# A change to a kernel

A Trainium2 kernel in raw Bass. Each change is traced through the code before it is run; then its result is given, and at the end why.

## The inputs

The reference program's inputs, by name, type and shape:

~~~text
x: float32 [16, 128, 256]
ctx_2048: float32 [16, 128, 256]
L0_attn_w_qkv: float32 [6144, 256]
L0_attn_w_o: float32 [256, 2048]
L0_xattn_Wq: float32 [128, 128]
L0_xattn_bq: float32 [128]
L0_xattn_Wk: float32 [128, 128]
L0_xattn_bk: float32 [128]
L0_xattn_Wv: float32 [128, 128]
L0_xattn_bv: float32 [128]
L0_xattn_Wo: float32 [128, 128]
L0_xattn_bo: float32 [128]
L0_ffn_gate_w: float32 [8, 256]
L0_ffn_shared_gate_w: float32 [1, 256]
L0_ffn_shared_gate_up_w: float32 [1408, 256]
L0_ffn_shared_down_w: float32 [256, 704]
L0_ffn_w13: float32 [8, 352, 256]
L0_ffn_w2: float32 [8, 256, 176]
L1_attn_Ws: float32 [256, 32]
L1_attn_Wa: float32 [256, 32]
L1_attn_Wo: float32 [256, 256]
L1_attn_bo: float32 [256]
L1_xattn_w: float32 [256]
L1_xattn_u: float32 [256]
L1_ffn_norm_w: float32 [256]
L1_ffn_gate_w: float32 [16, 256]
L1_ffn_gate_b: float32 [16]
L1_ffn_w1: float32 [16, 512, 256]
L1_ffn_b1: float32 [16, 512]
L1_ffn_w2: float32 [16, 256, 256]
L1_ffn_b2: float32 [16, 256]
~~~

## The kernel

This version passes the check below. Parts that the changes do not touch are left out, as marked.

~~~python
from contextlib import ExitStack
import concourse.bass as bass
import numpy as np
from concourse import mybir
F32 = mybir.dt.float32
BF16 = mybir.dt.bfloat16
F32R = mybir.dt.float32r
ALU = mybir.AluOpType
ACT = mybir.ActivationFunctionType
AX = mybir.AxisListType
P = 128
B = 16
D = 256
KC = D // P
H = 16
HD = 128
G = 4
HG = H // G
GW = HG * HD
# ... lines 20 to 31 left out
def reached(eng, sem, count):
    if not isinstance(count, int) or count > 0:
        eng.wait_ge(sem, count)
class Room:
    def __init__(self, nc, stack, prefix, banks, early=None):
        self.nc, self.stack, self.prefix, self.banks = nc, stack, prefix, list(banks)
        self.early = early or {}
        self.taken = []
    def sb(self, name, shape, dt=F32):
        return self.stack.enter_context(self.nc.sbuf_tensor(f"{self.prefix}_{name}", shape, dt))
    def ps(self, shape):
        bank = self.banks.pop(0)[:]
        return bank if len(shape) == 2 else bank.rearrange("p (a b) -> p a b", a=shape[1])
    def sem(self, name):
        self.taken.append(self.nc.alloc_semaphore(name=f"{self.prefix}_{name}"))
        return self.taken[-1]
    def sems(self, names):
        return [self.sem(n) for n in names.split()]
    def close(self):
        with self.nc.Block() as block:
            @block.gpsimd
            def _(pool):
                self.nc.clear_and_free_semaphores(self.taken)
class RowNorm:
    def __init__(self, nc, room, X, eps):
        self.nc, self.X, self.eps, self.in_loop = nc, X, eps, True
        self.row = room.sb("row", [P, D])
        self.moments = room.sb("moments", [P, 6])
        self.all_moments = room.sb("all_moments", [P, B, 6])
        self.stats = room.sb("stats", [P, B, 2])
        self.root = room.sb("root", [P, B])
        self.rstd = room.sb("rstd", [P, B])
        self.row_ready, self.kept, self.bn_ready, self.moments_ready = room.sems(
            "row_ready row_kept bn_ready moments_ready")
        self.stats_ready, self.root_ready, self.rstd_ready, self.normed = room.sems(
            "stats_ready root_ready rstd_ready normed")
    def put(self, dve, b):
        nc = self.nc
        dve.wait_ge(self.row_ready, b + 1)
        nc.vector.tensor_scalar(self.X[:, bass.ds(b * D, D)], self.row[:], 0.0, None,
                                ALU.add).then_inc(self.kept, 1)
        nc.vector.bn_stats(self.moments[:], self.row[:]).then_inc(self.bn_ready, 1)
        dve.wait_ge(self.bn_ready, b + 1)
        nc.vector.tensor_scalar(self.all_moments[:, bass.ds(b, 1), :].rearrange("p b s -> p (b s)"),
                                self.moments[:], 0.0, None, ALU.add).then_inc(self.moments_ready, 1)
# ... lines 77 to 85 stand in the diff
                                  bias=self.eps[:]).then_inc(self.root_ready, 1)
    def vector_part(self, dve):
        nc = self.nc
        dve.wait_ge(self.moments_ready, B)
        for b in range(B):
            nc.vector.bn_aggr(self.stats[:, b], self.all_moments[:, b]).then_inc(self.stats_ready, 1)
        dve.wait_ge(self.root_ready, 1)
        nc.vector.reciprocal(self.rstd[:], self.root[:]).then_inc(self.rstd_ready, 1)
        dve.wait_ge(self.rstd_ready, 1)
        if self.in_loop:
            dve.wait_ge(self.kept, B)
        for b in range(B):
            row = self.X[:, b * D:(b + 1) * D]
            nc.vector.tensor_scalar(row, row, self.stats[:, b, 0:1], self.rstd[:, b:b + 1],
                                    ALU.subtract, ALU.mult).then_inc(self.normed, 1)
def split_product(nc, out, stationary, moving, start, stop):
    (s_hi, s_lo), (m_hi, m_lo) = stationary, moving
    nc.tensor.matmul(out, s_hi, m_hi, start=start, stop=False)
    nc.tensor.matmul(out, s_hi, m_lo, start=False, stop=False)
    return nc.tensor.matmul(out, s_lo, m_hi, start=False, stop=stop)
def self_attention(nc, room, A, X, ident, eps):
    wqkv_hi, wqkv_lo = (room.sb(f"wqkv_{n}", [P, KC, G, 3, GW], F32R) for n in ("hi", "lo"))
    NW, SLOTS, PIECE = KC * G, 2, 3 * GW
    staged = [room.early["ctx"][:, n * PIECE:(n + 1) * PIECE] for n in range(SLOTS)]
    WO_PIECES = 4
    HP = H // WO_PIECES
    wo_hi, wo_lo = (room.sb(f"wo_{n}", [P, H, D], F32R) for n in ("hi", "lo"))
    cos = room.sb("cos", [P, HD])
    sin = room.sb("sin", [P, HD])
    mask = room.sb("mask", [P, P])
    xin = room.sb("xin", [P, D])
    xT_hi, xT_lo = (room.sb(f"xT_{n}", [P, KC, P], F32R) for n in ("hi", "lo"))
    t1 = room.sb("t1", [P, 2, GW])
    t2 = room.sb("t2", [P, 2, GW])
    qk = room.sb("qk", [P, 2, GW])
    qkT = room.sb("qkT", [P, 2, GW])
    v = room.sb("v", [P, G, GW])
    s = room.sb("s", [P, HG, P])
    p = room.sb("p", [P, HG, P])
    negmax = room.sb("negmax", [P, HG])
    total = room.sb("total", [P, HG])
    inverse = room.sb("inverse", [P, HG])
    pT = room.sb("pT", [P, HG, P])
    oT_hi, oT_lo = (room.sb(f"oT_{n}", [P, HG, P], F32R) for n in ("hi", "lo"))
    norm = RowNorm(nc, room, X, eps)
    qkv_ps = [room.ps([P, GW]) for n in ("q_ps", "k_ps", "v_ps")]
    turn_ps = room.ps([P, GW])
    y_ps = room.ps([P, GW])
    s_ps = room.ps([P, HG, P])
    pT_ps = room.ps([P, HG, P])
    o_ps = room.ps([P, HG, P])
    x_loaded, table_loaded, early_loaded = room.sems("x_loaded table_loaded early_loaded")
    w_loaded = [room.sem(f"w_loaded{n}") for n in range(SLOTS)]
    xin_ready, xT_done, xT_copied = room.sems("xin_ready xT_done xT_copied")
    made = room.sems("q_made k_made v_made")
    taken = room.sems("q_taken k_taken v_taken")
    rotated = room.sems("q_rotated k_rotated")
    turned = room.sems("q_turned k_turned")
    copied = room.sems("qT_copied kT_copied")
    xT_split, oT_split, w_hi, w_split = room.sems("xT_split oT_split w_hi w_split")
    s_made, s_taken, s_max, max_ready, e_ready = room.sems("s_made s_taken s_max max_ready e_ready")
    inv_ready, p_ready, pT_made, pT_copied = room.sems("inv_ready p_ready pT_made pT_copied")
    o_made, oT_copied, wo_done = room.sems("o_made oT_copied wo_done")
    SCALE = float(1.0 / np.sqrt(HD))
    U = B * G
    def sequences(eng, unit, tail):
        for g in range(G):
            unit(0, g)
        with eng.Fori(1, B - 1) as b:
            for g in range(G):
                unit(b, g)
        for n in range(G + tail):
            unit(B - 1 + n // G, n % G)
    PIECES = [range(0, 2), range(2, 4), range(4, 6), range(6, NW + WO_PIECES)]
    def piece(wqkv, wo, n):
        if n < NW:
            return wqkv[:, n % KC, n // KC].rearrange("p i e -> p (i e)"), staged[n % SLOTS]
        at = (n - NW) * HP
        return wo[:, at:at + HP].rearrange("p h d -> p (h d)"), staged[n % SLOTS][:, 0:HP * D]
    def live(b, g, back=0):
        return not isinstance(b, int) or 0 <= b * G + g - back < B * G
    def has_next(b):
        return not isinstance(b, int) or b + 1 < B
    with nc.Block() as block:
        @block.sync
        def _(sp):
            sp.dma_start(X[:, 0:D], A["x"][:, 0, :]).then_inc(x_loaded, 16)
            for n in range(NW + WO_PIECES):
                g, c = n // KC, n % KC
                reached(sp, w_split, n - SLOTS + 1)
                if n < NW:
                    sp.dma_start(staged[n % SLOTS], A["wqkv"][:, c, g].rearrange("p i e -> p (i e)")).then_inc(
                        w_loaded[n % SLOTS], 16)
                else:
                    at = (n - NW) * HP
                    sp.dma_start(staged[n % SLOTS][:, 0:HP * D],
                                 A["wo"][:, at:at + HP].rearrange("p h d -> p (h d)")).then_inc(w_loaded[n % SLOTS], 16)
            sp.wait_ge(w_split, NW + WO_PIECES)
            load(sp, A, EARLY, room.early, early_loaded)
            sp.wait_ge(early_loaded, 16 * len(EARLY))
        @block.gpsimd
        def _(pool):
            def unit(b, g):
                u = b * G + g
                for i in range(2):
                    pool.wait_ge(taken[i], u + 1)
                    reached(pool, turned[i], u)
                    nc.gpsimd.tensor_tensor(qk[:, i], t1[:, i], t2[:, i],
                                            ALU.add).then_inc(rotated[i], 1)
                if g == 0 and has_next(b):
                    pool.wait_ge(xT_done, b + 1)
                    nc.gpsimd.tensor_copy(xin[:], X[:, bass.ds((b + 1) * D, D)]).then_inc(xin_ready, 1)
            pool.wait_ge(x_loaded, 16)
            nc.gpsimd.tensor_copy(xin[:], X[:, 0:D]).then_inc(xin_ready, 1)
            pool.wait_ge(table_loaded, 64)
            sequences(pool, unit, 0)
        @block.scalar
        def _(act):
            act.dma_start(cos[:], A["cos"]).then_inc(table_loaded, 16)
            act.dma_start(sin[:], A["sin"]).then_inc(table_loaded, 16)
            act.dma_start(mask[:], A["mask"]).then_inc(table_loaded, 16)
            act.dma_start(X[:, D:B * D].rearrange("p (b d) -> p b d", b=B - 1),
                          A["x"][:, 1:B, :]).then_inc(table_loaded, 16)
            def split_weights(pieces):
                for n in pieces:
                    act.wait_ge(w_loaded[n % SLOTS], 16 * (n // SLOTS + 1))
                    hi, raw = piece(wqkv_hi, wo_hi, n)
                    nc.scalar.copy(hi, raw).then_inc(w_hi, 1)
            def copy_xT(b):
                act.wait_ge(xT_done, b + 1)
# ... lines 216 to 221 stand in the diff
                        reached(act, s_made, u - 1)
                        nc.scalar.copy(qkT[:, i], turn_ps[:]).then_inc(copied[i], 1)
                if live(b, g, 2):
                    act.wait_ge(pT_made, u - 1)
                    reached(act, o_made, u - 2)
                    nc.scalar.copy(pT[:], pT_ps[:]).then_inc(pT_copied, 1)
                if live(b, g):
                    act.wait_ge(made[2], u + 1)
                    reached(act, o_made, u - 3)
                    nc.scalar.copy(v[:, g], qkv_ps[2][:]).then_inc(taken[2], 1)
                    if g == G - 1 and has_next(b):
                        copy_xT(b + 1)
                if live(b, g, 2):
                    act.wait_ge(o_made, u - 1)
                    reached(act, wo_done, u - 2)
                    nc.scalar.copy(oT_hi[:], o_ps[:]).then_inc(oT_copied, 1)
                if live(b, g, 1):
                    act.wait_ge(max_ready, u)
                    reached(act, pT_made, u - 1)
                    for h in range(HG):
# ... lines 242 to 249 stand in the diff
            norm.scalar_part(act)
        @block.tensor
        def _(pe):
            def turn(i, b, g):
                u = b * G + g
                pe.wait_ge(rotated[i], u)
                if i == 0:
                    reached(pe, copied[1], u - 1)
                    if g == 0 and has_next(b - 1 if isinstance(b, int) else b):
                        pe.wait_ge(xT_split, b + 1)
                else:
                    pe.wait_ge(copied[0], u)
                for h in range(HG):
                    m = nc.tensor.transpose(turn_ps[:, h * HD:(h + 1) * HD],
                                            qk[:, i, h * HD:(h + 1) * HD], ident[:])
                m.then_inc(turned[i], 1)
            def project(i, b, g):
                u = b * G + g
                reached(pe, taken[i], u)
                if i == 0:
                    if g == 0:
                        pe.wait_ge(xT_split, b + 1)
                    if isinstance(b, int) and b == 0:
                        pe.wait_ge(w_split, (g + 1) * KC)
                for c in range(KC):
                    m = split_product(nc, qkv_ps[i][:], (xT_hi[:, c], xT_lo[:, c]),
                                      (wqkv_hi[:, c, g, i], wqkv_lo[:, c, g, i]), c == 0, c == KC - 1)
                m.then_inc(made[i], 1)
            def turn_x(b):
                pe.wait_ge(xin_ready, b + 1)
                for c in range(KC):
                    m = nc.tensor.transpose(turn_ps[:, c * P:(c + 1) * P], xin[:, c * P:(c + 1) * P], ident[:])
                m.then_inc(xT_done, 1)
            def project_heads(b, g):
                u, gh = b * G + g, (g - 3) % G
                pe.wait_ge(oT_split, u - 2)
                if isinstance(b, int) and u == 3:
                    pe.wait_ge(w_split, NW + WO_PIECES)
                if gh == 0:
                    reached(pe, norm.row_ready, (b if g == 3 else b - 1))
                for h in range(HG):
                    at = gh * HG + h
                    m = split_product(nc, y_ps[:, 0:D], (oT_hi[:, h], oT_lo[:, h]), (wo_hi[:, at], wo_lo[:, at]),
                                      at == 0, at == H - 1)
                m.then_inc(wo_done, 1)
            def unit(b, g):
                u = b * G + g
# ... lines 297 to 312 left out
                if live(b, g):
                    project(2, b, g)
                    if g == G - 1 and has_next(b):
# ... lines 316 to 324 left out
                if live(b, g, 2):
                    pe.wait_ge(pT_copied, u - 1)
                    reached(pe, oT_split, u - 2)
                    for h in range(HG):
                        m = nc.tensor.matmul(o_ps[:, h], v[:, (g - 2) % G, h * HD:(h + 1) * HD],
                                             pT[:, h], start=True, stop=True)
                    m.then_inc(o_made, 1)
            turn_x(0)
            sequences(pe, unit, 3)
        @block.vector
        def _(dve):
            half = HD // 2
            def rotate(i, b, g):
                u = b * G + g
                src = qkv_ps[i][:].rearrange("p (h e) -> p h e", h=HG)
                a = t1[:, i].rearrange("p (h e) -> p h e", h=HG)
                c = t2[:, i].rearrange("p (h e) -> p h e", h=HG)
                dve.wait_ge(made[i], u + 1)
                reached(dve, rotated[i], u)
                nc.vector.tensor_tensor(a, src, cos[:, None, :].to_broadcast([P, HG, HD]), ALU.mult)
                nc.vector.tensor_tensor(c[:, :, 0:half], src[:, :, half:HD],
                                        sin[:, None, 0:half].to_broadcast([P, HG, half]), ALU.mult)
                nc.vector.tensor_tensor(c[:, :, half:HD], src[:, :, 0:half],
                                        sin[:, None, half:HD].to_broadcast([P, HG, half]),
                                        ALU.mult).then_inc(taken[i], 1)
            def split_weights(pieces):
                for n in pieces:
                    dve.wait_ge(w_hi, n + 1)
                    lo, raw = piece(wqkv_lo, wo_lo, n)
                    hi, _ = piece(wqkv_hi, wo_hi, n)
                    nc.vector.tensor_tensor(lo, raw, hi.bitcast(F32), ALU.subtract).then_inc(w_split, 1)
            def split_xT(b):
                dve.wait_ge(xT_copied, b + 1)
                nc.vector.tensor_tensor(xT_lo[:].rearrange("p c t -> p (c t)"), turn_ps[:, 0:D],
                                        xT_hi[:].rearrange("p c t -> p (c t)").bitcast(F32),
                                        ALU.subtract).then_inc(xT_split, 1)
            def unit(b, g):
                u = b * G + g
                if live(b, g, 3):
                    dve.wait_ge(oT_copied, u - 2)
                    nc.vector.tensor_tensor(oT_lo[:], o_ps[:], oT_hi[:].bitcast(F32), ALU.subtract).then_inc(oT_split, 1)
                if live(b, g, 2):
                    dve.wait_ge(e_ready, u - 1)
                    nc.vector.reciprocal(inverse[:], total[:]).then_inc(inv_ready, 1)
                    dve.wait_ge(inv_ready, u - 1)
                    nc.vector.tensor_tensor(p[:], p[:], inverse[:, :, None].to_broadcast([P, HG, P]),
                                            ALU.mult).then_inc(p_ready, 1)
# ... lines 372 to 377 stand in the diff
                                            ALU.add).then_inc(norm.row_ready, 1)
                    norm.put(dve, b - 1)
                if g == G - 1 and live(b, g) and has_next(b):
                    split_xT(b + 1)
                if live(b, g, 1):
                    dve.wait_ge(s_made, u)
                    reached(dve, e_ready, u - 1)
                    nc.vector.scalar_tensor_tensor(s[:], s_ps[:], SCALE,
                                                   mask[:, None, :].to_broadcast([P, HG, P]),
# ... lines 387 to 394 stand in the diff
            sequences(dve, unit, 3)
            norm.vector_part(dve)
def cross_attention(nc, room, A, X, ident, eps):
    FD = 8
    RUNS = ((0, 3, 0), (3, 2, 1), (5, 1, 2))
    SHIFT = FD * 6
    NPAR = 2
    VW = 32
    SCALE = float(1.0 / np.sqrt(P))
    N_STACK = 2 * len(RUNS)
    R = 4
    up, down = room.early["up"], room.early["down"]
    spread = nc.dram_tensor("spread", [R, 6, P, D], BF16, kind="Internal").ap()
    ctx = room.early["ctx"]
    w = room.early["xw"]
    bias = room.early["xbias"]
    bq = room.sb("bq", [P, 1])
    full = room.sb("full", [P, 2, D])
    rest = room.sb("rest", [P, 2, D])
    part = room.sb("part", [P, 3, 2, D], BF16)
    cin = [room.sb(f"cin{j}", [P, D]) for j in range(2)]
    QS = [room.sb(f"QS{j}", [P, H, D], BF16) for j in range(R)]
    KS = [room.sb(f"KS{j}", [P, H, D], BF16) for j in range(R)]
    zero = room.sb("zero", [NPAR, H * D], BF16)
    V = [room.sb(f"V{j}", [P, KC, H, VW]) for j in range(R)]
    negmax = room.sb("negmax", [P, KC, H])
    high = room.sb("high", [P, KC, H], BF16)
    pair = room.sb("pair", [P, KC, NPAR, H])
    shift = room.sb("shift", [NPAR * H, D], BF16)
    pr = [room.sb(f"pr{j}", [P, KC, D]) for j in range(4)]
    oT = room.sb("oT", [P, 4, D])
    inverse = room.sb("inverse", [P, KC, H])
    o = room.sb("o", [P, KC, H, FD])
    onT = room.sb("onT", [P, D])
    norm = RowNorm(nc, room, X, eps)
    a_ps = room.ps([P, KC, D])
    b_ps = room.ps([P, KC, D])
    m_ps = [room.ps([P, KC, D]) for j in range(2)]
    s_ps = [room.ps([P, KC, D]) for j in range(2)]
    o_ps = [room.ps([P, KC, D]) for j in range(2)]
    cin_ready, next_loaded, early_loaded = room.sems("cin_ready next_loaded early_loaded")
    zero_ready, v_cleared, parts_out, zeroed, stacked, shifted = room.sems(
        "zero_ready v_cleared parts_out zeroed stacked shifted")
    cleared = [room.sem(f"cleared{j}") for j in range(R)]
# ... lines 439 to 453 left out
    def exists(b):
        return not isinstance(b, int) or 0 <= b < B
    with nc.Block() as block:
        @block.sync
        def _(sp):
            def stack(b, j):
# ... lines 460 to 463 left out
                if isinstance(b, int) and b < R:
# ... lines 465 to 490 left out
        def _(pool):
# ... lines 492 to 497 left out
            def work(r, j):
                if isinstance(r, int) and r < R - 1:
# ... lines 500 to 510 left out
        def _(act):
# ... lines 512 to 523 left out
            def work(r, j):
                for h in range(H):
# ... lines 526 to 547 left out
                    if h == 13 and exists(r):
                        act.wait_ge(v_made, r + 1)
                        if isinstance(r, int) and r < R - 1:
# ... lines 551 to 559 left out
            norm.scalar_part(act)
        @block.tensor
        def _(pe):
# ... lines 563 to 578 left out
            def work(r, j):
                i = (j - 2) % R
                for h in range(H):
# ... lines 582 to 602 left out
                    if h == 3 and exists(r - 3):
# ... lines 604 to 606 left out
                        elif r > B:
                            pe.wait_ge(onT_copied, r - 3)
                            pe.wait_ge(norm.row_ready, r - 3)
# ... lines 610 to 637 left out
                    if h == 12 and exists(r):
                        reached(pe, norm.row_ready, r - 2)
# ... lines 640 to 653 left out
        def _(dve):
# ... lines 655 to 664 left out
            def work(r, j):
                for g in range(H):
# ... lines 667 to 674 left out
                    if g == 10 and exists(r - 3):
                        dve.wait_ge(y_made, r - 2)
                        nc.vector.scalar_tensor_tensor(norm.row[:], b_ps[:, 0], bias[:, 3:4],
                                                       X[:, bass.ds((r - 3) * D, D)], ALU.add,
                                                       ALU.add).then_inc(norm.row_ready, 1)
                        norm.put(dve, r - 3)
                    if isinstance(r, int) and r == 0 and g in (0, 5, 10):
# ... lines 682 to 695 left out
            norm.vector_part(dve)
def ffn(nc, room, A, X, ident, eps):
    E, W, SW = 8, 176, 704
    GROUPS = [(e * W, W, e) for e in range(E)] + [(E * W + at, min(256, SW - at), E) for at in range(0, SW, 256)]
    NG = len(GROUPS)
# ... lines 701 to 731 left out
    norm = RowNorm(nc, room, X, eps)
# ... lines 733 to 753 left out
    def exists(b):
        return not isinstance(b, int) or 0 <= b < B
# ... lines 756 to 761 left out
    with nc.Block() as block:
        @block.gpsimd
        def _(pool):
# ... lines 765 to 767 left out
            def work(r, j):
                if exists(r + 1):
                    copy(r + 1)
                if isinstance(r, int) and r == 0:
# ... lines 772 to 777 left out
        def _(act):
# ... lines 779 to 783 left out
            def split_weights(k):
                nc.scalar.copy(up_hi[:, :, columns(k)], up[:, :, columns(k)]).then_inc(w_hi, 1)
# ... lines 786 to 789 left out
            def work(r, j):
                for k in range(NG):
# ... lines 792 to 807 left out
                    if isinstance(r, int) and r == 0:
                        if k + AHEAD < NG:
                            split_weights(k + AHEAD)
# ... lines 811 to 813 left out
            for k in range(AHEAD):
                split_weights(k)
            router_exp(0)
            rounds(act, work)
            norm.scalar_part(act)
        @block.tensor
        def _(pe):
# ... lines 821 to 831 left out
            def down(b, k):
                pe.wait_ge(hT_split, b * NB + k + 1)
                if k == 0:
                    reached(pe, norm.row_ready, b)
# ... lines 836 to 839 left out
            def work(r, j):
                for k in range(NG):
                    if exists(r):
# ... lines 843 to 846 left out
                        if isinstance(r, int) and r == 0:
# ... lines 848 to 866 left out
                    if k == NG - 1 and isinstance(r, int) and r == 0:
# ... lines 868 to 876 left out
        def _(dve):
# ... lines 878 to 910 left out
            def split_weights(k):
                dve.wait_ge(w_hi, k + 1)
                nc.vector.tensor_tensor(up_lo[:, :, columns(k)], up[:, :, columns(k)],
                                        up_hi[:, :, columns(k)].bitcast(F32), ALU.subtract).then_inc(w_split, 1)
            def work(r, j):
                for k in range(NG):
# ... lines 917 to 939 left out
                    if isinstance(r, int) and r == 0 and k + AHEAD < NG:
                        split_weights(k + AHEAD)
                    if k == 8 and exists(r - 1):
                        dve.wait_ge(down_done, r * NB)
                        nc.vector.tensor_tensor(norm.row[:], X[:, bass.ds((r - 1) * D, D)], y_ps[:, 0:D],
                                                ALU.add).then_inc(norm.row_ready, 1)
                        norm.put(dve, r - 1)
# ... lines 947 to 950 left out
            for k in range(AHEAD):
                split_weights(k)
# ... lines 953 to 955 left out
            norm.vector_part(dve)
def low_rank_attention(nc, room, A, X, ident, eps):
# ... lines 958 to 972 left out
    norm = RowNorm(nc, room, X, eps)
# ... lines 974 to 995 left out
    def exists(b):
        return not isinstance(b, int) or 0 <= b < B
    with nc.Block() as block:
# ... lines 999 to 1003 left out
        def _(pool):
            def work(r, j):
                if exists(r):
                    reached(pool, norm.row_ready, r - 5)
                    reached(pool, o_made, r - R + 1)
                    nc.gpsimd.tensor_copy(xin[j][:], X[:, bass.ds(r * D, D)]).then_inc(xin_ready, 1)
                if exists(r - 2):
                    if not exists(r):
                        pool.wait_ge(norm.row_ready, r - 5)
# ... lines 1013 to 1016 left out
        def _(act):
# ... lines 1018 to 1041 left out
            norm.scalar_part(act)
        @block.tensor
        def _(pe):
            def work(r, j):
# ... lines 1046 to 1060 left out
                if exists(r - 3):
                    pe.wait_ge(oT_copied, r - 2)
                    reached(pe, norm.row_ready, r - 3)
# ... lines 1064 to 1084 left out
        def _(dve):
            def work(r, j):
# ... lines 1087 to 1094 left out
                if exists(r - 3):
                    dve.wait_ge(y_made, r - 2)
                    dve.wait_ge(xb_ready, r - 2)
                    nc.vector.tensor_tensor(norm.row[:], xb[(j - 3) % R][:], y_ps[:, 0:D], ALU.add).then_inc(norm.row_ready, 1)
                    norm.put(dve, r - 3)
# ... lines 1100 to 1105 left out
            norm.vector_part(dve)
def wkv(nc, room, A, X, ident, eps):
    BG = 4
    NG = B // BG
    T1 = P + 1
    LOW = -1.0e38
    U = NG * KC
# ... lines 1113 to 1133 left out
    norm = RowNorm(nc, room, X, eps)
# ... lines 1135 to 1143 left out
    def rounds(eng, work):
        for r in range(-1, U + 2):
            work(r, r % 2, r // 2)
    def exists(u):
        return 0 <= u < U
# ... lines 1149 to 1152 left out
    with nc.Block() as block:
# ... lines 1154 to 1183 left out
        def _(act):
# ... lines 1185 to 1200 left out
            norm.scalar_part(act)
# ... lines 1202 to 1219 left out
        def _(dve):
# ... lines 1221 to 1263 left out
                dve.wait_ge(ready, 2 * c + 1)
                nc.vector.tensor_scalar(decay[c][:, :, 1:], zeros[:, :, 1:], wu[:, 0, c:c + 1], None,
                                        ALU.add).then_inc(ready, 1)
            dve.wait_ge(ready, 2 * KC)
            rounds(dve, work)
            norm.all_rows(dve, added, U)
            norm.vector_part(dve)
def mixture(nc, room, A, X, ident, eps):
    E, I, TOP = 16, 256, 4
    IC = I // P
    LIMIT, ALPHA = 7.0, 1.702
    PAD = E + 8 - TOP
    NT = 512
    TT = B * P // NT
    TB = NT // P
    R = 2
    norm_w, w_gate, b_gate, b2, b1 = (room.early[n] for n in ("m_norm", "m_gate", "m_bgate", "m_b2", "m_b1"))
    w1 = [room.sb(f"w1_{j}", [P, KC, IC, 2, P]) for j in range(R)]
    w2 = [room.sb(f"w2_{j}", [P, IC, D]) for j in range(R)]
    w1_hi, w1_lo = ([room.sb(f"w1_{n}{j}", [P, KC, IC, 2, P], F32R) for j in range(R)] for n in ("hi", "lo"))
    w2_hi, w2_lo = ([room.sb(f"w2_{n}{j}", [P, IC, D], F32R) for j in range(R)] for n in ("hi", "lo"))
    ss = room.sb("ss", [P, B])
    rms = room.sb("rms", [P, B])
    scale = room.sb("scale", [P, B])
    tin = [room.sb(f"tin{j}", [P, D]) for j in range(R)]
    tT1 = [room.sb(f"tT1_{j}", [P, KC, P]) for j in range(R)]
    tT = room.sb("tT", [P, KC * B * P])
    tT_hi, tT_lo = (room.sb(f"tT_{n}", [P, KC * B * P], F32R) for n in ("hi", "lo"))
    logits = room.sb("logits", [P, B, PAD])
    best = room.sb("best", [P, B, 8])
    places = room.sb("places", [P, B, 8])
    left = room.sb("left", [P, B, PAD])
    below = room.sb("below", [P, B, E])
    chosen = room.sb("chosen", [P, B, E])
    expd = room.sb("expd", [P, B, E])
    kept = room.sb("kept", [P, B, E])
    total = room.sb("total", [P, B])
    inverse = room.sb("inverse", [P, B])
    gates = room.sb("gates", [P, B * E])
    gT = room.sb("gT", [E, 4, TB * P])
    a = [room.sb(f"a{j}", [P, NT]) for j in range(2)]
    sg = [room.sb(f"sg{j}", [P, NT]) for j in range(2)]
    ag = [room.sb(f"ag{j}", [P, NT]) for j in range(2)]
    bb = [room.sb(f"bb{j}", [P, NT]) for j in range(2)]
# ... lines 1308 to 1313 stand in the diff
    g_ps, b_ps = y_ps[0] + y_ps[1], up_ps[0] + up_ps[1]
    ready, filled, squared, rms_ready, scale_ready = room.sems("ready filled squared rms_ready scale_ready")
    w1_loaded = room.sems("w1_loaded0 w1_loaded1")
    w2_loaded = room.sems("w2_loaded0 w2_loaded1")
    tin_ready, t_turned, t_copied, t_kept = room.sems("tin_ready t_turned t_copied t_kept")
    l_made, l_ready, best_ready, list_ready, left_ready, below_ready = room.sems(
        "l_made l_ready best_ready list_ready left_ready below_ready")
    chosen_ready, e_ready, kept_ready, total_ready, inv_ready, g_ready = room.sems(
        "chosen_ready e_ready kept_ready total_ready inv_ready g_ready")
    g_turned, g_copied, b2_made, b2_added = room.sems("g_turned g_copied b2_made b2_added")
    up_made, a_ready, b_ready, sg_ready, ag_ready, act_ready = room.sems(
        "up_made a_ready b_ready sg_ready ag_ready act_ready")
    t_hi, t_lo, w_hi, w_lo, a_hi, a_lo = room.sems("t_hi t_lo w_hi w_lo a_hi a_lo")
    down_done, y_added = room.sems("down_done y_added")
    def prologue(eng, work):
        for r in range(R):
            work(r, r % R)
        with eng.Fori(R, B - 1, R) as r:
            for j in range(R):
                work(r + j, j)
        work(B, 0)
    def exists(b):
        return not isinstance(b, int) or 0 <= b < B
    U = E * TT
    def experts(eng, work):
        for e in range(R):
            for tt in range(TT):
                work(e, tt, e)
        with eng.Fori(R, E - R - 1, R) as e:
            for j in range(R):
                for tt in range(TT):
                    work(e + j, tt, j)
        for e in range(E - R, E):
            for tt in range(TT):
                work(e, tt, e % R)
        work(E, 0, 0)
    def loads(e, j):
        return 16 * (e // R + 1) if isinstance(e, int) else (e - j) * (16 // R) + 16
    def following(e, j):
        return None if isinstance(e, int) and e + 1 >= E else (e + 1, 1 - j)
    def live(e, tt, back=0):
        return not isinstance(e, int) or 0 <= e * TT + tt - back < U
    with nc.Block() as block:
        @block.sync
# ... lines 1358 to 1373 left out
        def _(pool):
# ... lines 1375 to 1380 left out
            def split_weights(e, j):
                for n, (raw, hi, lo) in enumerate(((w1, w1_hi, w1_lo), (w2, w2_hi, w2_lo))):
                    pool.wait_ge(w_hi, 2 * e + n + 1)
                    nc.gpsimd.tensor_tensor(lo[j][:], raw[j][:], hi[j][:].bitcast(F32), ALU.subtract).then_inc(w_lo, 1)
            def unit(e, tt, j):
                if live(e, tt):
                    u = (e * TT + tt) * IC
# ... lines 1388 to 1391 left out
                    for ic in range(IC):
                        pool.wait_ge(a_hi, u + ic + 1)
                        nc.gpsimd.tensor_tensor(act_lo[tt % 2][:, ic], act_[tt % 2][:, ic],
                                                act_hi[tt % 2][:, ic].bitcast(F32), ALU.subtract).then_inc(a_lo, 1)
                    if tt == 1 and following(e, j):
                        split_weights(*following(e, j))
            split_weights(0, 0)
            prologue(pool, work)
            pool.wait_ge(t_kept, B)
            for n in range(KC * TT):
                at = (n % KC * TT + n // KC) * NT
# ... lines 1403 to 1407 left out
        def _(act):
# ... lines 1409 to 1416 left out
            def split_weights(e, j):
                for n, (raw, hi, loaded) in enumerate(((w1, w1_hi, w1_loaded), (w2, w2_hi, w2_loaded))):
                    act.wait_ge(loaded[j], loads(e, j))
                    reached(act, down_done, (e - 1) * TT)
                    nc.scalar.copy(hi[j][:], raw[j][:]).then_inc(w_hi, 1)
            def unit(e, tt, j):
                if live(e, tt):
                    u = (e * TT + tt) * IC
# ... lines 1425 to 1428 left out
                    for ic in range(IC):
                        act.wait_ge(act_ready, u + ic + 1)
                        reached(act, down_done, e * TT + tt - 1)
                        nc.scalar.copy(act_hi[tt % 2][:, ic], act_[tt % 2][:, ic]).then_inc(a_hi, 1)
                    if tt == 1 and following(e, j):
                        split_weights(*following(e, j))
# ... lines 1435 to 1440 left out
            split_weights(0, 0)
            prologue(act, work)
            act.wait_ge(t_kept, B)
            for n in range(KC * TT):
                at = (n % KC * TT + n // KC) * NT
# ... lines 1446 to 1452 left out
            norm.scalar_part(act)
        @block.tensor
        def _(pe):
# ... lines 1456 to 1469 left out
            def unit(e, tt, j):
                u = e * TT + tt
                if live(e, tt):
                    if tt == 0:
                        pe.wait_ge(w_lo, 2 * (e + 1))
                    if isinstance(e, int) and e == 0:
                        pe.wait_ge(t_lo, (tt + 1) * KC)
                    for ic in range(IC):
                        reached(pe, b_ready, (u - 1) * IC + ic + 1)
                        reached(pe, a_ready, (u - 1) * IC + ic + 1)
                        for h in range(2):
                            for c in range(KC):
                                at = c * B * P + tt * NT
# ... lines 1483 to 1485 left out
                if live(e, tt, 1):
                    i = j if tt else 1 - j
                    v = (tt - 1) % 2
                    pe.wait_ge(a_lo, u * IC)
                    reached(pe, y_added, u - 2)
                    for n in range(TB):
# ... lines 1492 to 1499 left out
            for n in range(4):
                for q in range(TB):
                    at = (n * TB + q) * E
# ... lines 1503 to 1505 left out
            for n in range(B // 2):
                pe.wait_ge(g_copied, n // 2 + 1)
                reached(pe, b2_added, n - 3)
                for q in range(2):
                    b = 2 * n + q
                    m = nc.tensor.matmul(b_ps[n % 4][:, q * D:(q + 1) * D], gT[:, b // TB, b % TB * P:(b % TB + 1) * P],
# ... lines 1512 to 1516 left out
        def _(dve):
# ... lines 1518 to 1532 left out
                nc.vector.tensor_tensor(below[:], logits[:, :, 0:E], best[:, :, 0:1].to_broadcast([P, B, E]),
                                        ALU.subtract).then_inc(below_ready, 1)
                dve.wait_ge(list_ready, 1)
                for b in range(B):
                    nc.vector.match_replace(left[:, b], places[:, b], logits[:, b], NEG).then_inc(left_ready, 1)
                dve.wait_ge(left_ready, B)
                nc.vector.tensor_tensor(chosen[:], left[:, :, 0:E], logits[:, :, 0:E], ALU.not_equal).then_inc(chosen_ready, 1)
                dve.wait_ge(chosen_ready, 1)
                dve.wait_ge(e_ready, 1)
                nc.vector.tensor_tensor(kept[:], expd[:], chosen[:], ALU.mult).then_inc(kept_ready, 1)
                dve.wait_ge(kept_ready, 1)
                nc.vector.tensor_reduce(total[:], kept[:], AX.X, ALU.add).then_inc(total_ready, 1)
                dve.wait_ge(total_ready, 1)
                nc.vector.reciprocal(inverse[:], total[:]).then_inc(inv_ready, 1)
                dve.wait_ge(inv_ready, 1)
                nc.vector.tensor_tensor(gates[:].rearrange("p (b e) -> p b e", b=B), kept[:],
                                        inverse[:, :, None].to_broadcast([P, B, E]), ALU.mult).then_inc(g_ready, 1)
            def unit(e, tt, j):
                u = e * TT + tt
                if live(e, tt):
                    for ic in range(IC):
                        n = u * IC + ic
                        dve.wait_ge(up_made, 2 * n + 1)
                        reached(dve, ag_ready, n - 1)
                        nc.vector.tensor_scalar(a[ic][:], up_ps[ic][0][:], b1[:, bass.ds(e, 1), 0, ic],
                                                LIMIT, ALU.add, ALU.min).then_inc(a_ready, 1)
                        dve.wait_ge(up_made, 2 * n + 2)
                        reached(dve, act_ready, n - 1)
                        nc.vector.tensor_scalar(bb[ic][:], up_ps[ic][1][:], b1[:, bass.ds(e, 1), 1, ic],
                                                LIMIT + 1.0, ALU.add, ALU.min).then_inc(b_ready, 1)
                    dve.wait_ge(b_ready, (u + 1) * IC)
                    for ic in range(IC):
                        n = u * IC + ic
                        dve.wait_ge(ag_ready, n + 1)
                        reached(dve, a_lo, (u - 1) * IC)
                        nc.vector.scalar_tensor_tensor(act_[tt % 2][:, ic], bb[ic][:], 1.0 - LIMIT, ag[ic][:],
                                                       ALU.max, ALU.mult).then_inc(act_ready, 1)
                if live(e, tt, 1):
                    v = (tt - 1) % 2
                    dve.wait_ge(down_done, u)
                    for n in range(TB):
                        at = (tt - 1) % TT * TB + n
                        eb = e if tt else e - 1
                        row = X[:, at * D:(at + 1) * D]
# ... lines 1577 to 1582 stand in the diff
            dve.wait_ge(rms_ready, 1)
            nc.vector.reciprocal(scale[:], rms[:]).then_inc(scale_ready, 1)
            dve.wait_ge(scale_ready, 1)
            nc.vector.tensor_scalar(b1[:, :, 1], b1[:, :, 1], 1.0, None, ALU.add).then_inc(filled, 1)
            dve.wait_ge(filled, 1)
            prologue(dve, work)
            route()
            for n in range(B // 2):
                dve.wait_ge(b2_made, n + 1)
                rows = X[:, n * 2 * D:(n + 1) * 2 * D]
# ... lines 1593 to 1599 stand in the diff
    inv = (f(1.0) / np.power(f(10000.0), np.arange(0, HD, 2, dtype=f) / f(HD))).astype(f)
    ang = np.arange(P, dtype=f)[:, None] * inv[None, :]
    c, s = np.cos(ang).astype(f), np.sin(ang).astype(f)
    return np.concatenate([c, c], -1), np.concatenate([-s, s], -1)
def band_mask(window):
    i, j = np.arange(P)[:, None], np.arange(P)[None, :]
    return np.where((j <= i) & (j > i - window), 0.0, NEG).astype(np.float32)
def by_feature(w, name):
    if name in "vo":
        return w
    return w.reshape(H, P // H, -1).transpose(1, 0, 2).reshape(w.shape)
def lay_out(t):
    c = np.ascontiguousarray
    t = {k: np.asarray(v) for k, v in t.items()}
    cos, sin = rotary_tables()
    up = [w for w in t["L0_ffn_w13"]]
    g, u = np.split(t["L0_ffn_shared_gate_up_w"], 2)
    for at in range(0, len(g), 256):
        up += [g[at:at + 256], u[at:at + 256]]
    down = np.concatenate([t["L0_ffn_w2"].transpose(0, 2, 1).reshape(-1, D), t["L0_ffn_shared_down_w"].T])
    return {
        "x": c(t["x"].transpose(1, 0, 2)),
        "ident": np.eye(P, dtype=np.float32),
        "cos": cos, "sin": sin, "mask": band_mask(WINDOW),
        "wqkv": c(t["L0_attn_w_qkv"].reshape(3, G, GW, KC, P).transpose(4, 3, 1, 0, 2)),
        "ctx": c(t["ctx_2048"].transpose(1, 0, 2)).reshape(P, B * D),
        "xw": c(np.stack([by_feature(t[f"L0_xattn_W{n}"], n).T for n in "qkvo"], 1)),
        "xbias": c(np.stack([by_feature(t[f"L0_xattn_b{n}"], n) for n in "qkvo"], 1)),
        "causal": band_mask(P),
        "m_norm": c(t["L1_ffn_norm_w"].reshape(KC, P).T),
        "m_gate": c(t["L1_ffn_gate_w"].T.reshape(KC, P, 16).transpose(1, 0, 2)),
        "m_bgate": t["L1_ffn_gate_b"],
        "m_b2": t["L1_ffn_b2"],
        "m_b1": c(t["L1_ffn_b1"].reshape(16, KC, P, 2).transpose(2, 0, 3, 1)),
        "m_w1": c(t["L1_ffn_w1"].reshape(16, KC, P, 2, KC, P).transpose(0, 5, 4, 1, 3, 2)).reshape(16, P, -1),
        "m_w2": c(t["L1_ffn_w2"].reshape(16, D, KC, P).transpose(0, 3, 2, 1)).reshape(16, P, -1),
        "w_wu": c(np.stack([t["L1_xattn_w"], t["L1_xattn_u"]]).reshape(2, KC, P).transpose(2, 0, 1)),
        "r_rank": c(np.stack([t["L1_attn_Ws"], t["L1_attn_Wa"]], 1).reshape(KC, P, 2, 32).transpose(1, 0, 2, 3)),
        "r_wo": c(t["L1_attn_Wo"].T.reshape(KC, P, D).transpose(1, 0, 2)),
        "r_bo": t["L1_attn_bo"],
        "f_router": c(np.concatenate([t["L0_ffn_gate_w"], t["L0_ffn_shared_gate_w"]]).reshape(9, KC, P).transpose(2, 1, 0)),
        "f_up": c(np.concatenate(up, 0).reshape(-1, KC, P).transpose(2, 1, 0)),
        "f_down": c(np.concatenate([down, np.zeros((-len(down) % P, D), np.float32)]).reshape(-1, P, D).transpose(1, 0, 2)),
        "wo": c(t["L0_attn_w_o"].reshape(D, H, P).transpose(2, 1, 0)),
    }
def program(nc, A, out, stages="ABCDEF"):
    with ExitStack() as outer:
        banks = [outer.enter_context(nc.psum_tensor(f"bank{n}", [P, 512], F32)) for n in range(8)]
        room = Room(nc, outer, "all", banks)
        X = room.sb("X", [P, B * D])
# ... lines 1650 to 1718 left out
~~~

## The check

Each version is built for the chip and then run in the instruction-level simulator with its race detector on. The run must end, and the outputs must be finite and agree with the reference within bounds. A version can fail by a data race, a semaphore race, a deadlock, NaN or inf, wrong values, a read of memory that it has not written, or a refusal by the build. The simulator fills memory that was never written with NaN and refuses most reads of bytes that still belong to an earlier tile.

## Change 1, to the kernel above

~~~diff
--- before.py
+++ after.py
@@ -77,9 +77,11 @@
     def all_rows(self, dve, added, count):
         dve.wait_ge(added, count)
         for b in range(B):
-            m = self.nc.vector.bn_stats(self.all_moments[:, b], self.X[:, b * D:(b + 1) * D])
-            m.then_inc(self.moments_ready, 1)
+            self.moments_of(dve, b)
         self.in_loop = False
+    def moments_of(self, dve, b):
+        self.nc.vector.bn_stats(self.all_moments[:, b],
+                                self.X[:, b * D:(b + 1) * D]).then_inc(self.moments_ready, 1)
     def scalar_part(self, act):
         act.wait_ge(self.stats_ready, B)
         self.nc.scalar.activation(self.root[:], self.stats[:, :, 1], ACT.Sqrt,
@@ -216,6 +218,8 @@
                 nc.scalar.copy(xT_hi[:].rearrange("p c t -> p (c t)"), turn_ps[:, 0:D]).then_inc(xT_copied, 1)
             def unit(b, g):
                 u = b * G + g
+                if isinstance(b, int) and b == 0 and g + 1 < G:
+                    split_weights(PIECES[g + 1])
                 if live(b, g, 1):
                     for i in range(2):
                         act.wait_ge(turned[i], u)
@@ -242,8 +246,6 @@
                         e = nc.scalar.activation(p[:, h], s[:, h], ACT.Exp, bias=negmax[:, h:h + 1],
                                                  accum_out=total[:, h:h + 1])
                     e.then_inc(e_ready, 1)
-                if isinstance(b, int) and b == 0 and g + 1 < G:
-                    split_weights(PIECES[g + 1])
             copy_xT(0)
             split_weights(PIECES[0])
             sequences(act, unit, 2)
@@ -372,6 +374,8 @@
                 if live(b, g):
                     rotate(0, b, g)
                     rotate(1, b, g)
+                if isinstance(b, int) and b == 0 and g + 1 < G:
+                    split_weights(PIECES[g + 1])
                 if g == 2 and live(b, g, 6):
                     dve.wait_ge(wo_done, b * G)
                     nc.vector.tensor_tensor(norm.row[:], X[:, bass.ds((b - 1) * D, D)], y_ps[:, 0:D],
@@ -387,8 +391,6 @@
                                                    ALU.mult, ALU.add).then_inc(s_taken, 1)
                     dve.wait_ge(s_taken, u)
                     nc.vector.tensor_reduce(negmax[:], s[:], AX.X, ALU.max, negate=True).then_inc(max_ready, 1)
-                if isinstance(b, int) and b == 0 and g + 1 < G:
-                    split_weights(PIECES[g + 1])
             split_xT(0)
             split_weights(PIECES[0])
             dve.wait_ge(table_loaded, 64)
@@ -1308,6 +1310,7 @@
     act_ = [room.sb(f"act{j}", [P, IC, NT]) for j in range(2)]
     act_hi, act_lo = ([room.sb(f"act_{n}{j}", [P, IC, NT], F32R) for j in range(2)] for n in ("hi", "lo"))
     norm = RowNorm(nc, room, X, eps)
+    norm.in_loop = False
     up_ps = [[room.ps([P, NT]) for h in range(2)] for ic in range(IC)]
     y_ps = [[room.ps([P, 2, D]) for h in range(2)] for j in range(2)]
     x_ps, l_ps = up_ps[0], up_ps[1]
@@ -1577,6 +1580,10 @@
                         m = nc.vector.scalar_tensor_tensor(row, y_ps[v][n // 2][:, n % 2],
                                                            gates[:, bass.ds(at * E + eb, 1)], row, ALU.mult, ALU.add)
                     m.then_inc(y_added, 1)
+                    if isinstance(e, int) and u - 1 >= (E - 1) * TT:
+                        dve.wait_ge(y_added, u)
+                        for n in range(TB):
+                            norm.moments_of(dve, (tt - 1) % TT * TB + n)
             nc.vector.memset(logits[:], NEG)
             nc.vector.memset(places[:], NEG).then_inc(ready, 1)
             dve.wait_ge(ready, 1)
@@ -1593,7 +1600,6 @@
                 nc.vector.scalar_tensor_tensor(rows, rows, 2.0, b_ps[n % 4][:], ALU.mult, ALU.add).then_inc(b2_added, 1)
             dve.wait_ge(b2_added, B // 2)
             experts(dve, unit)
-            norm.all_rows(dve, y_added, U)
             norm.vector_part(dve)
 def rotary_tables():
     f = np.float32
~~~

### Trace

1. Hunks in order.
 - RowNorm: the `bn_stats` body of `all_rows` moves into `moments_of` (X, all_moments, moments_ready).
 - Scalar unit of self_attention: `split_weights(PIECES[g + 1])` moves from the end of the unit to its start (w_loaded, w_hi, staged).
 - Vector unit: the same call moves from the end to just after both rotates (w_split, wqkv_lo, wo_lo).
 - mixture: `in_loop = False`, moments taken inside `unit` for the last expert, and the final `all_rows` removed.

2. RowNorm first. `moments_of` issues the same instruction, and `all_rows` keeps its wait, so wkv still gets `count`, 16 increments and `in_loop = False`.

3. Does mixture reach moments_ready = 16? The guard is `u - 1 >= (E - 1) * TT`, with E=16 and TT=4, so u is 61, 62, 63 and 64.
 - u=61 is (15,1), rows 0..3. u=62 gives 4..7, u=63 gives 8..11.
 - u=64 is (16,0), where (0-1)%4=3 gives rows 12..15.
 - The integer range `range(E - R, E)` covers e=15, and `work(E, 0, 0)` covers the last. Four by four is 16.

4. Are those rows final and visible? Each unit increments y_added once, on the last `scalar_tensor_tensor`. After unit u the count is u, and `dve.wait_ge(y_added, u)` stands before the reads. The Trainium skill's Vector page says the DRAIN does not make same-engine read-after-write safe; this semaphore does, with the queue strict FIFO. Expert 15 is the last addition to each row. `vector_part` waits for moments_ready 16 and normalises later. kept is never incremented here, and `in_loop = False` skips its wait. This part holds.

5. Weight pieces: NW=8, WO_PIECES=4, two staged slots. PIECES = {0,1}, {2,3}, {4,5}, {6..11}. The sync engine loads n only after w_split ≥ n-1. Scalar's hi copy waits for that load, and Vector's lo waits `w_hi, n + 1`.

6. Trip u=0. Scalar at unit start wants pieces 2 and 3, which need w_split 1 and 2. Vector supplied both from PIECES[0] before its sequence. Vector's rotates need made[0] and made[1] at 1, and PE needs w_split 2 and xT_split 1. Vector then splits 2 and 3, giving w_split 4. No cycle.

7. Trip u=1. Scalar wants pieces 4 and 5, with w_split 3 and 4, both produced in Vector's u=0. Scalar proceeds to its turned/copied work. Vector's rotates see made = 2 and then give w_split 6.

8. Trip u=2. Scalar wants pieces 6..11 before anything else. Pieces 6 and 7 need w_split 5 and 6, available from u=1. Piece 8 needs w_split 7, which is Vector's lo of piece 6. That now stands after `rotate(0, 0, 2)` and `rotate(1, 0, 2)`, so it needs made[0] ≥ 3 and made[1] ≥ 3 from PE. Before the rotates Vector waits e_ready ≥ 1, which Scalar gave at the end of its u=1, so that is no obstacle.

9. Can PE make made[1] = 3 while Scalar is held? In PE's u=2, `turn(1, ...)` does `pe.wait_ge(copied[0], u)`, that is 2. The second copied[0] is Scalar's copy in unit u=2, now after all of PIECES[3]. If `turn(1)` precedes `project(1)`, the ring closes: Scalar waits for load 8, sync for w_split 7, Vector for made[1] 3, PE for copied[0] 2, Scalar.

10. The order of the turns and of projects 0 and 1 is in lines 297 to 312, left out. Printed lines limit it. `turn` at i == 0, g == 0 has its own xT_split wait, identical to `project(0)`'s, which suggests `turn(0)` comes before `project(0)`. `project(2)` stands alone after that region, so the projections are not one block, consistent with turns and projections interleaved to cover the copy latency. Under that order, or with both turns first, `project(1)` follows `turn(1)`. Only both projections ahead of `turn(1)` escapes.

11. Was the ring absent before? Scalar's PIECES[3] came after its u=2 copies, so copied[0] = 2 was delivered first, and PE could reach made[1] = 3. The old order is safe under either PE order; the new one only under one.

12. Data hazards of the move: staged slots are still guarded by w_split and w_loaded, and the hi and lo destinations are disjoint per piece. PE's first uses wait for w_split (g+1)*KC, at most 8, and 12 for wo. No race appears.

13. Weighing: the mixture part closes through the y_added wait. The remaining fault is the ring at u=2, which is met in the first stage on every schedule if PE turns k before projecting k. The hidden PE order leaves doubt, but the printed waits point that way. The forecast is a deadlock among Scalar, sync, Vector and PE.

Verdict before the run: it deadlocks (chance of passing: 32 in 100).

### Result

The version deadlocked.

~~~text
DeadlockException: Deadlock detected!
simulate(): machine quiescent with 44 timeline(s) still parked — deadlock:
  core 0 I-124: parked on SemWait { wait: SyncWait { sync_type: semaphore, id: 124, ant_name: Some("A_k_taken"), wait_mode: sem_ge_imm, wait_value: Some(3), wait_reg: None }, receive_overhead_ns: 8 }
  core 0 I-1371: parked on SemWait { wait: SyncWait { sync_type: semaphore, id: 121, ant_name: Some("A_k_made"), wait_mode: sem_ge_imm, wait_value: Some(3), wait_reg: None }, receive_overhead_ns: 11 }
  core 0 I-245: parked on SemWait { wait: SyncWait { sync_type: semaphore, id: 115, ant_name: Some("A_w_loaded0"), wait_mode: sem_ge_imm, wait_value: Some(80), wait_reg: None }, receive_overhead_ns: 8 }
  core 0 I-592: parked on SemWait { wait: SyncWait { sync_type: semaphore, id: 130, ant_name: Some("A_qT_copied"), wait_mode: sem_ge_imm, wait_value: Some(2), wait_reg: None }, receive_overhead_ns: 29 }
[cut]
~~~

## Trying a fix

Step 9 found this ring. `A_w_loaded0` at 80 is Scalar's piece 8, `A_k_made` at 3 is Vector's, and `A_qT_copied` at 2 is PE's; Pool follows on `A_k_taken`. The sync wait is not printed before the cut. Scalar's copies must precede its pieces.

~~~diff
--- before.py
+++ after.py
@@ -219,6 +219,4 @@
             def unit(b, g):
                 u = b * G + g
-                if isinstance(b, int) and b == 0 and g + 1 < G:
-                    split_weights(PIECES[g + 1])
                 if live(b, g, 1):
                     for i in range(2):
@@ -226,4 +224,6 @@
                         reached(act, s_made, u - 1)
                         nc.scalar.copy(qkT[:, i], turn_ps[:]).then_inc(copied[i], 1)
+                if isinstance(b, int) and b == 0 and g + 1 < G:
+                    split_weights(PIECES[g + 1])
                 if live(b, g, 2):
                     act.wait_ge(pT_made, u - 1)
~~~

At u=2 both copies now precede piece 8, so PE can reach made[1] = 3, Vector can finish its rotates and raise w_split to 7, and sync can load piece 8. The split still stands earlier in the unit than before the change. The new risk is a left-out PE wait between the turns and project(1) on Scalar's later pT, v or exp work of the same unit; the printed counts make that unlikely. The mixture part, hidden so far, traces clean. Chance of passing: 90 in 100.

The patched version passed the check.

The pass confirms that both copies ahead of the pieces open the ring; the patched version was not run on a chip. It cures the fault, but "must precede its pieces" is too wide: only pieces from 8 on depend on the qT copy of the same unit. Pieces 4 to 7 give up their early place. The forecast that no other PE wait stood in the way rested on left-out lines; the printed counts alone could not show it, and the pass bears it out. Vector's split ahead of its rotates, not run, would also open the ring.

## Why change 1 failed

A cycle of semaphore waits with no other source of increments never ends. Before the change, Scalar's qT and kT copies stood ahead of `split_weights(PIECES[g + 1])` in the unit, so at u=2 PE's wait was met before Scalar asked for piece 6 or any later piece. A chip would hang too, since the Trainium skill's page on debugging hangs names unsatisfiable waits as a cause; not run there.

The trace in hindsight. The forecast was right, and steps 8 and 9 decided it. Step 10 rested on the left-out PE order and inferred that `turn(1)` comes before `project(1)`; the message settles it, since PE waits on qT_copied 2 while k_made is below 3. It also shows that Vector was past its q_made wait and stood in `rotate(1, 0, 2)`. Step 11's claim that the old order is safe "under either PE order" is not run for the other order. The closings for mixture in steps 3 and 4 are not tested by the failing run; the patched version keeps those lines and passed.

To carry over. When a block of waits is moved ahead of a copy on one engine, follow each increment that the block needs back through the other engines, here through the loader's slot wait and the partner call that stands behind the rotates on Vector, and ask whether it depends on that copy.
